# A change to a kernel

A Trainium2 kernel in raw Bass. Each change is traced through the code before it is run; then its result is given, and at the end why.

## The inputs

The reference program's inputs, by name, type and shape:

~~~text
x: float32 [8, 256, 160]
ctx_768: float32 [8, 512, 96]
L0_xattn_Wq: float32 [160, 160]
L0_xattn_Wk: float32 [96, 160]
L0_xattn_Wv: float32 [96, 160]
L0_xattn_Wq_ca: float32 [4, 160]
L0_xattn_Wk_ca: float32 [96, 160]
L0_xattn_Wv_ca: float32 [96, 160]
L0_xattn_Wout: float32 [160, 160]
L0_xattn_b_out: float32 [160]
L1_xattn_g1: float32 [160]
L1_xattn_be1: float32 [160]
L1_xattn_wq1: float32 [160, 1280]
L1_xattn_wk1: float32 [160, 1280]
L1_xattn_wv1: float32 [160, 1280]
L1_xattn_wo1: float32 [1280, 160]
L1_xattn_bo1: float32 [160]
L1_xattn_g2: float32 [160]
L1_xattn_be2: float32 [160]
L1_xattn_wq2: float32 [160, 1280]
L1_xattn_wk2: float32 [96, 1280]
L1_xattn_wv2: float32 [96, 1280]
L1_xattn_wo2: float32 [1280, 160]
L1_xattn_bo2: float32 [160]
L1_xattn_g3: float32 [160]
L1_xattn_be3: float32 [160]
L1_xattn_w_ff1: float32 [160, 1280]
L1_xattn_b_ff1: float32 [1280]
L1_xattn_w_ff2: float32 [640, 160]
L1_xattn_b_ff2: float32 [160]
~~~

## The kernel

This version passes the check below. Parts that the changes do not touch are left out, as marked.

~~~python
import math
from contextlib import ExitStack
import numpy as np
import concourse.bass as bass
from concourse import mybir
F32 = mybir.dt.float32
F32R = mybir.dt.float32r
BF16 = mybir.dt.bfloat16
F16 = mybir.dt.float16
ACT = mybir.ActivationFunctionType
ALU = mybir.AluOpType
AX = mybir.AxisListType
P = 128
NB, SEQ, HID = 8, 256, 160
QT = SEQ // P
NT = NB * QT
HA, HB = P, HID - P
REP = P // HB
CTX, CDIM = 512, 96
HEADS, DH = 20, 64
# ... lines 21 to 25 left out
DV = DH + 1
# ... lines 27 to 30 left out
class Ring:
# ... lines 32 to 36 left out
    def count(self, kind, period, pos, which=None):
# ... lines 38 to 50 left out
    def read(self, kind, period, key):
        return self.count(kind, period, self.keys[kind].index(key) + 1, False)
# ... lines 53 to 60 left out
        for before in self.BEFORE[kind]:
# ... lines 62 to 80 left out
def load_stacked(engine, out, w, semaphore):
    engine.dma_start(out, w[HA:HID, :][None, :, :].to_broadcast([REP, HB, w.shape[1]])).then_inc(semaphore, 16)
VECTORS = 5
def load_vectors(engine, g, be, bo, gain, shift, bo_row, semaphore):
    for out, v in ((gain, g), (shift, be)):
        column = v.rearrange("(p a) -> p a", a=1)
        engine.dma_start(out[:, 0:1], column[0:HA, :]).then_inc(semaphore, 16)
        load_stacked(engine, out[:, 1:2], column, semaphore)
    engine.dma_start(bo_row[:, :], bo.rearrange("(a n) -> a n", a=1).to_broadcast([P, HID])).then_inc(semaphore, 16)
class SelfWeights:
    PIECES = (("q", "a"), ("q", "b"), ("k", "a"), ("k", "b"), ("v", "a"), ("v", "b"), ("o", "a"))
    def __init__(self, nc, stack, dram):
        def sb(what, shape, dt):
            return stack.enter_context(nc.sbuf_tensor(f"sw_{what}", shape, dt))
# ... lines 95 to 106 left out
    def allocate_raw(self, stack):
        raw = stack.enter_context(self.nc.sbuf_tensor("sw_raw", [P, 2 * INNER], F32))
# ... lines 109 to 115 left out
    def load_pair(self, engine, n):
# ... lines 117 to 121 left out
        engine.dma_start(self.raw["a"], d["w" + "qkv"[n]][0:HA, :]).then_inc(self.loaded[0], 16)
        load_stacked(engine, self.raw["b"], d["w" + "qkv"[n]], self.loaded[1])
    def operands(self, n):
# ... lines 125 to 129 left out
        high, low, stacked = (t[:, :] for t in {"q": self.q, "k": self.k, "v": self.v}[w])
        return (raw, high, low, rows) if part == "a" else (raw, stacked, stacked, rows)
    def high(self, engine, n):
# ... lines 133 to 135 left out
        self.nc.scalar.copy(high, raw).then_inc(self.rounded, 1)
    def low(self, engine, n):
        engine.wait_ge(self.rounded, n + 1)
        raw, high, low, rows = self.operands(n)
        self.nc.gpsimd.tensor_tensor(low[rows], raw[rows], high[rows], ALU.subtract).then_inc(self.split, 1)
        engine.wait_ge(self.split, n + 1)
class CrossWeights:
    PIECES = 4
    def __init__(self, nc, stack, dram):
        def sb(what, shape, dt=F32R):
            return stack.enter_context(nc.sbuf_tensor(f"cw_{what}", shape, dt, side="right"))
# ... lines 147 to 157 left out
    def allocate_raw(self, stack):
        self.raw = [stack.enter_context(self.nc.sbuf_tensor(f"cw_raw{i}", [P, INNER], F32)) for i in range(2)]
    def load(self, engine):
        d = self.dram
        engine.dma_start(self.raw[0][:, :], d["wq"][0:HA, :]).then_inc(self.loaded[0], 16)
# ... lines 163 to 168 left out
    def split_piece(self, engine, n):
        rows = (slice(0, P), slice(0, P), slice(0, CDIM), slice(0, CDIM))[n]
        low_rows = slice(P // 2, P) if n == 1 else rows
        high = (self.q[0], self.q[2], self.k[0], self.v[0])[n]
        low = (self.q[1], self.q[2], self.k[1], self.v[1])[n]
# ... lines 174 to 178 left out
        self.nc.gpsimd.tensor_tensor(low[low_rows, :], raw[low_rows, :], high[low_rows, :], ALU.subtract).then_inc(self.split, 1)
        engine.wait_ge(self.split, n + 1)
class LateRaw:
    def __init__(self, nc, stack, dram):
        self.dram = dram
        raw = stack.enter_context(nc.sbuf_tensor("lr_raw", [P, 4 * DFF], F32, side="right"))
        self.wo_h = stack.enter_context(nc.sbuf_tensor("lr_wo_h", [P, NCH, HID], BF16, side="right"))
        self.wo_l = stack.enter_context(nc.sbuf_tensor("lr_wo_l", [P, NCH, HID], F16, side="right"))
        self.gain, self.shift = (stack.enter_context(nc.sbuf_tensor(f"lr_{what}", [P, 2], F32, side="right")) for what in ("gain", "shift"))
        self.b1_col = stack.enter_context(nc.sbuf_tensor("lr_b1_col", [P, 2 * DFF // P], F32, side="right"))
# ... lines 189 to 196 left out
    def load_first(self, engine):
        w1 = self.dram["w1"]
        engine.dma_start(self.first_a, w1[0:HA, :]).then_inc(self.loaded, 16)
# ... lines 200 to 205 left out
def attention(nc, name, cross, x, ident, ctx_dram, weights, background):
# ... lines 207 to 210 left out
    MAX, MT, SCORE, WEIGH = 2, 3, 4, 5
    KEPT = 4
    def kept(parity, p):
        return (p + PAIRS % KEPT * parity) % KEPT
    SCALE = float(DH) ** -0.5
# ... lines 216 to 221 left out
    def extras(kind, s):
        out = []
        has_prev, has_nxt, has_cur = kind != "first", kind in ("first", "steady"), kind != "tail"
        if has_prev and s in (2, 3, 5):
            out.append(("ot", "prev", (s + 3) // 2))
        if cross and has_nxt and s == 4:
            out.append(("ctx", "nxt", 0))
        if has_nxt and s == 4:
            out.append(("ln", "nxt", 0))
        if has_prev and s in (6, 7):
            out.append(("out", "prev", s - 6))
        if has_cur and s in (8, 9):
            out.append(("ot", "cur", s - 8))
        out += [("v", "nxt", v) for v in (VALUES[0].get(s, ()) if has_nxt else ())]
        out += [("v", "cur", v) for v in (VALUES[1].get(s, ()) if has_cur else ())]
        return out
    def items(kind, s):
        cur, more = kind != "tail", extras(kind, s)
        last = ROUNDS - 1
        out = []
        if (s >= MT and cur) or (s < MT and kind != "first"):
            out.append((0, ("mt", s)))
# ... lines 244 to 261 left out
    ring = Ring(all_keys, NB, ("mt",))
    PRE = sum(key[1] == "pre" for key in ring.keys["first"])
    def projected_by(kind, s, period):
        key = ("kproj" if cross else "proj", (s - MAX) % PAIRS)
        if s >= MAX:
            return ring.read(kind, period, key)
        return ring.read("last", NB - 1, key) if kind == "tail" else ring.read("steady", period - 1, key)
    def before(s, d, cur, prev):
        if s >= d:
            return cur and (cur, s - d)
        return prev and (prev, s - d + PAIRS)
    stack = ExitStack()
    with stack:
        def sb(what, shape, dt):
            return stack.enter_context(nc.sbuf_tensor(f"{name}_{what}", shape, dt))
        def bank(what, n=1):
            return stack.enter_context(nc.psum_tensor(f"{name}_{what}", [P, n * 512], F32))
        def sem(what):
            return stack.enter_context(nc.semaphore(f"{name}_{what}"))
        wq, wk, wv = weights.q, weights.k, weights.v
        wo_h, wo_l = (background.wo_h, background.wo_l) if cross else (weights.wo_h, weights.wo_l)
        gain, shift, bo_row = weights.gain, weights.shift, weights.bo_row
# ... lines 284 to 289 stand in the diff
        ident_b = sb("ident_b", [P, P], BF16)
        xn = sb("xn", [P, QT, 2, P], F32)
        stats = sb("stats", [P, QT, 6], F32)
        mean_var = sb("mean_var", [P, QT, 2], F32)
        var_eps = sb("var_eps", [P, QT], F32)
        rstd = sb("rstd", [P, QT], F32)
        ln_t = sb("ln_t", [P, 2, SEQ], F32)
        ln_h = [sb(f"ln_h{i}", [P, 2, SEQ], F32R) for i in range(2)]
# ... lines 298 to 318 left out
        score_bank = bank("score", 2)
# ... lines 320 to 327 left out
        filled = sem("filled")
        emptied = sem("emptied")
        shifted = sem("shifted")
        stats_ready = sem("stats_ready")
# ... lines 332 to 339 stand in the diff
        max_filled = sem("max_filled")
        max_read = sem("max_read")
        max_hi = sem("max_hi")
        max_split = sem("max_split")
# ... lines 344 to 367 left out
            background.load_first(sp)
        @block.gpsimd
        def _(pool):
            def inverse_root(b):
# ... lines 372 to 378 stand in the diff
                pool.wait_ge(wo_hi, 1)
                nc.gpsimd.tensor_tensor(wo_l[:, :, :], background.wo, wo_h[:, :, :], ALU.subtract).then_inc(wo_split, 1)
            def split_maxima(batch, p):
                b, _ = batch
# ... lines 383 to 387 left out
            def slot(kind, s, cur, prev, nxt):
                if s == 2 and nxt is not None:
                    inverse_root(nxt[0])
                if s == 4 and prev is not None:
                    rows = x[:, bass.ds(prev[0] * QT, QT), :]
                    nc.gpsimd.tensor_tensor(rows, rows, bo_row[:, None, :].to_broadcast([P, QT, HID]), ALU.add).then_inc(x_bo_ready, 1)
                for r in range(ROUNDS):
                    if r == ROUNDS - 1 and (work := before(s, MAX, cur, prev)) is not None:
                        split_maxima(*work)
                    if (work := before(s, SCORE, cur, prev)) is not None:
                        (b, _), p = work
# ... lines 399 to 402 left out
                                                whole.bitcast(BF16)[:, 1::2], ALU.subtract).then_inc(probs_split, 1)
                if kind == "first":
                    if not cross and s < background.PIECES:
                        background.split_piece(pool, s)
# ... lines 407 to 412 stand in the diff
            nc.gpsimd.memset(minus[:, :], -1.0)
            nc.gpsimd.tensor_copy(ident_b[:, :], ident[:, :])
            nc.gpsimd.memset(maxima[:, :, :, :, :], 0.0)
            for i in range(2):
                ins = nc.gpsimd.memset(v_h[i][:, :, :, DH:DV], 1.0)
            ins.then_inc(consts, 1)
            periods(pool, slot)
        @block.scalar
        def _(act):
            def ln_transposed(kind, period, key, b):
                act.wait_ge(filled, ring.number(kind, period, key) + 1)
                bank_ = shared[ring.bank(kind, key)]
# ... lines 425 to 430 stand in the diff
                if what == "ln":
                    ln_transposed(kind, period, key, b)
                    return
                if what == "out":
                    return
                act.wait_ge(filled, ring.number(kind, period, key) + 1)
                bank_ = shared[ring.bank(kind, key)]
                if what == "ctx":
                    nc.scalar.copy(ctx_h[parity][:, :], bank_[0:CDIM, :]).then_inc(ctx_hi, 1)
                elif what == "v":
                    t, n = VU[i]
                    at, width = VN[n]
                    nc.scalar.copy(v_h[parity][:, t, at // DH:(at + width) // DH, 0:DH],
                                   bank_[:, 0:width].rearrange("p (h d) -> p h d", d=DH)).then_inc(v_hi, 1)
                elif what == "ot":
                    nc.scalar.copy(attn_th[:, 2 * i:2 * i + 2, :],
                                   bank_[:, :].rearrange("p (k q) -> p k q", k=2)).then_inc(attn_hi, 1)
            def projected(kind, s, cur, key):
                b, parity = cur
                act.wait_ge(filled, ring.number(kind, b, key) + 1)
                after(act, scored, b * RB + (s - KEPT + 1) * ROUNDS)
                at, width = (SEQ, KD) if key[0] == "kproj" else (0, SEQ if cross else SEQ + KD)
                nc.scalar.copy(qk_h[:, kept(parity, s), at:at + width], shared[ring.bank(kind, key)][:, 0:width]).then_inc(qk_hi, 1)
            def turn_shift(kind, period, key, work):
                act.wait_ge(filled, ring.number(kind, period, key) + 1)
                nc.scalar.copy(turned[:, work[1] % 2, :], shared[ring.bank(kind, key)][:, 0:SEQ]).then_inc(shifted, 1)
            def slot(kind, s, cur, prev, nxt):
                period = cur[0] if cur is not None else NB
                for r in range(ROUNDS):
                    if (work := before(s, SCORE, cur, prev)) is not None:
                        (b, _), p = work
                        n = p * ROUNDS + r
                        act.wait_ge(scored, b * RB + n + 1)
                        after(act, pv_done, b * PAIRS + p - 1)
                        nc.scalar.activation(probs[:, n % PR, :, :].rearrange("p j k -> p (j k)"), score_bank[:, :], ACT.Exp,
                                             scale=SCALE).then_inc(exped, 1)
                    for at, key in items(kind, s):
                        if at != r or key[0] == "weigh":
                            continue
                        if key[0] == "mt":
                            turn_shift(kind, period, key, before(s, MT, cur, prev))
                        elif key[0] in ("proj", "kproj"):
# ... lines 473 to 478 stand in the diff
        @block.vector
        def _(dve):
            def statistics(b):
                for t in range(QT):
                    nc.vector.bn_stats(stats[:, t, :], x[:, b * QT + t, :]).then_inc(stats_ready, 1)
                dve.wait_ge(stats_ready, b * QT + QT)
                nc.vector.tensor_copy(stats_seen[:, :], stats[:, :, 0])
# ... lines 486 to 514 stand in the diff
                                            ALU.subtract).then_inc(emptied, 1)
                elif what == "v":
                    t, n = VU[i]
                    at, width = VN[n]
# ... lines 519 to 528 left out
                elif what == "out":
                    dve.wait_ge(x_bo_ready, b + 1)
                    dve.wait_ge(filled, ring.number(kind, period, key) + 1)
                    row = x[:, b * QT + i, :]
                    nc.vector.tensor_tensor(row, bank_[:, 0:HID], row, ALU.add).then_inc(emptied, 1)
            def projected(kind, s, cur, key):
# ... lines 535 to 538 left out
                nc.vector.tensor_tensor(qk_l[:, kept(parity, s), at:at + width], shared[ring.bank(kind, key)][:, 0:width],
                                        qk_h[:, kept(parity, s), at:at + width], ALU.subtract).then_inc(emptied, 1)
            def slot(kind, s, cur, prev, nxt):
                period = cur[0] if cur is not None else NB
                for r in range(ROUNDS):
                    if (work := before(s, MAX, cur, prev)) is not None:
                        (b, _), p = work
                        dve.wait_ge(max_filled, b * RB + p * ROUNDS + r + 1)
                        if cross:
                            out, scores = top[:, p % 2, r, :], max_bank[:, :].rearrange("p (j k) -> p j k", j=2)
                        else:
# ... lines 550 to 557 stand in the diff
                        if key[0] in ("proj", "kproj"):
                            projected(kind, s, cur, key)
                        else:
                            extra(kind, period, key, {"cur": cur, "prev": prev, "nxt": nxt}[key[1]])
                if s == 1 and nxt is not None:
                    statistics(nxt[0])
                if (work := before(s, WEIGH, cur, prev)) is not None:
                    (b, parity), p = work
                    dve.wait_ge(pv_done, b * PAIRS + p + 1)
                    sums = pv_bank[:, 0:4 * DV].rearrange("p (g d) -> p g d", d=DV)
                    nc.vector.reciprocal(recip[:, :], sums[:, :, DH]).then_inc(recip_ready, 1)
                    dve.wait_ge(recip_ready, b * PAIRS + p + 1)
                    out = attn[:, :, kept(parity, p), :].rearrange("p t (h d) -> p h t d", h=2)
# ... lines 571 to 578 stand in the diff
            periods(dve, slot)
        @block.tensor
        def _(pe):
            def claim(kind, period, key):
                by_vector, by_scalar = ring.free(kind, period, key)
                after(pe, emptied, by_vector)
                after(pe, shifted, by_scalar)
                return shared[ring.bank(kind, key)]
            def extra(kind, period, key, batch):
                b, parity = batch
                what, _, i = key
                h, low = ln_h[parity], ln_l[parity]
# ... lines 591 to 595 left out
                elif what == "ln":
                    pe.wait_ge(xn_ready, b + 1)
                    bank_ = claim(kind, period, key)
                    for c in range(2):
                        for t in range(QT):
                            mm = nc.tensor.transpose(bank_[:, c * SEQ + t * P:c * SEQ + (t + 1) * P], xn[:, t, c, :], ident[:, :])
                elif what == "v":
# ... lines 603 to 606 left out
                    if cross:
                        if i == 0:
                            pe.wait_ge(emptied, ring.read(kind, period, ("ctx", key[1], 0)))
                        passes = [(ctx_h[parity][:, tok], wv[0][:, col]), (ctx_l[parity][:, tok], wv[0][:, col]),
                                  (ctx_h[parity][:, tok], wv[1][:, col])]
                    else:
                        if i == 0:
                            pe.wait_ge(ln_ready, b + 1)
                        passes = [(h[:, 0, tok], wv[0][:, col]), (low[:, tok], wv[0][:, col]),
# ... lines 616 to 625 left out
                elif what == "out":
                    bank_ = claim(kind, period, key)
                    if i == 0:
                        pe.wait_ge(emptied, ring.read(kind, period, ("ot", "prev", 4)))
# ... lines 630 to 635 left out
            def queries(out, h, low, w, col):
                for n, (lhs, rhs) in enumerate(((w[0], h[:, 0, :]), (w[0], low[:, :]), (w[1], h[:, 0, :]), (w[2], h[:, 1, :]))):
                    mm = nc.tensor.matmul(out, lhs[:, col], rhs, start=n == 0, stop=n == 3)
                return mm
            def project(kind, s, cur, key):
# ... lines 641 to 647 left out
                else:
                    if s == 0:
                        pe.wait_ge(ln_ready, b + 1)
                    mm = queries(bank_[:, 0:SEQ], ln_h[parity], ln_l[parity], wq, col)
                    if not cross:
                        mm = queries(bank_[:, SEQ:2 * SEQ], ln_h[parity], ln_l[parity], wk, col)
                mm.then_inc(filled, 1)
            def find_max(kind, s, r, work, period):
                (b, parity), p = work
# ... lines 657 to 670 left out
            def less_max(r, work):
                (b, parity), p = work
# ... lines 673 to 675 left out
                for j, half in enumerate(HALF):
                    nc.tensor.matmul(score_bank[:, j * 512:(j + 1) * 512].rearrange("p (c q) -> p c q", c=2), minus[half, :],
                                     turned[half, p % 2, None, :].to_broadcast([DH, 2, SEQ]), start=True, stop=False)
            def score(r, work):
                (b, parity), p = work
                at = kept(parity, p)
                for c in range(2):
                    keys = slice(SEQ + (2 * r + c) * P, SEQ + (2 * r + c + 1) * P)
                    for m, (ks, qs) in enumerate(((qk_h, qk_h), (qk_h, qk_l), (qk_l, qk_h))):
                        for j, half in enumerate(HALF):
                            mm = nc.tensor.matmul(score_bank[:, j * 512 + c * SEQ:j * 512 + (c + 1) * SEQ], ks[half, at, keys],
                                                  qs[half, at, 0:SEQ], start=False, stop=c == 1 and m == 2)
                mm.then_inc(scored, 1)
            def weigh(kind, s, group, work):
                (b, parity), p = work
                j, t = group // QT, group % QT
                if group == 0:
                    pe.wait_ge(probs_split, b * RB + (p + 1) * ROUNDS)
                    after(pe, attn_ready, b * PAIRS + p)
                    if p == 0:
                        pe.wait_ge(emptied, ring.read(kind, b, ("v", "cur", len(VU) - 1)))
# ... lines 697 to 707 left out
                    mm.then_inc(pv_done, 1)
            def slot(kind, s, cur, prev, nxt):
                period = cur[0] if cur is not None else NB
                for r in range(ROUNDS):
                    if (work := before(s, SCORE, cur, prev)) is not None:
                        less_max(r, work)
                    if (work := before(s, MAX, cur, prev)) is not None:
                        find_max(kind, s, r, work, period)
                    if (work := before(s, SCORE, cur, prev)) is not None:
                        score(r, work)
                    for at, key in items(kind, s):
                        if at != r:
                            continue
                        if key[0] == "mt":
                            (b, _), p = before(s, MT, cur, prev)
                            bank_ = claim(kind, period, key)
# ... lines 724 to 728 left out
                        elif key[0] == "weigh":
                            weigh(kind, s, key[1], before(s, WEIGH, cur, prev))
                        elif key[0] in ("proj", "kproj"):
                            project(kind, s, cur, key)
                        else:
                            extra(kind, period, key, {"cur": cur, "prev": prev, "nxt": nxt}[key[1]])
                if cross and kind == "first" and s == PAIRS - 1:
                    pe.wait_ge(wo_split, 1)
            for key in ring.keys["first"][:PRE]:
# ... lines 738 to 740 left out
def feed_forward(nc, x, ident, w2, raw, out_dram):
    name = "ff"
    FCH = DFF // P
    stack = ExitStack()
    with stack:
        def sb(what, shape, dt):
            return stack.enter_context(nc.sbuf_tensor(f"{name}_{what}", shape, dt))
        def bank(what):
            return stack.enter_context(nc.psum_tensor(f"{name}_{what}", [P, 512], F32))
        def sem(what):
            return stack.enter_context(nc.semaphore(f"{name}_{what}"))
# ... lines 752 to 758 left out
        low_rows = sb("low_rows", [P, 1], F32)
        stats_seen = sb("stats_seen", [P, QT], F32)
        xn = sb("xn", [P, QT, 2, P], F32)
        stats = sb("stats", [P, QT, 6], F32)
        mean_var = sb("mean_var", [P, QT, 2], F32)
        var_eps = sb("var_eps", [P, QT], F32)
        rstd = sb("rstd", [P, QT], F32)
        ln_t = sb("ln_t", [P, 2, SEQ], F32)
        ln_h = [sb(f"ln_h{i}", [P, 2, SEQ], F32R) for i in range(2)]
# ... lines 768 to 784 left out
        rstd_ready = sem("rstd_ready")
        xn_ready = sem("xn_ready")
        turned = sem("turned")
        ln_hi = sem("ln_hi")
        ln_ready = sem("ln_ready")
# ... lines 790 to 808 left out
        def _(sp):
            sp.dma_start(raw_2[:, :, :], w2.rearrange("(k p) n -> p k n", p=P)).then_inc(second, 16)
            def period(cur, prev, nxt, third):
                if prev is None:
                    return
                b, parity = prev
# ... lines 815 to 820 left out
        def _(pool):
            def inverse_root(b):
                pool.wait_ge(var_ready, b + 1)
                nc.gpsimd.tensor_tensor(var_eps[:, :], mean_var[:, :, 1], eps[:, :], ALU.add).then_inc(var_eps_ready, 1)
                pool.wait_ge(var_eps_ready, b + 1)
                nc.gpsimd.tensor_tensor(rstd[:, :], var_eps[:, :], half_neg[:, :], ALU.pow).then_inc(rstd_ready, 1)
            def low(b, parity, j):
# ... lines 828 to 830 left out
            def period(cur, prev, nxt, third):
                if prev is not None:
                    b = prev[0]
                    rows = x[:, bass.ds(b * QT, QT), :]
                    nc.gpsimd.tensor_tensor(rows, rows, b2_row[:, None, :].to_broadcast([P, QT, HID]), ALU.add).then_inc(x_b2_ready, 1)
# ... lines 836 to 849 left out
        def _(act):
            def ln_transposed(b, parity):
                act.wait_ge(turned, b + 1)
                after(act, ln_ready, b)
                for c in range(2):
                    nc.scalar.activation(ln_t[:, c, :], ln_bank[:, c * SEQ:(c + 1) * SEQ], ACT.Identity,
                                         bias=shift[:, c:c + 1], scale=gain[:, c:c + 1]).then_inc(ln_hi, 1)
                act.wait_ge(ln_hi, b * 3 + 2)
                nc.scalar.copy(ln_h[parity][:, :, :], ln_t[:, :, :]).then_inc(ln_hi, 1)
            def gate(b, j):
                act.wait_ge(hid_filled, b * FCH + j + 1)
                nc.scalar.activation(gated[:, j, :], hid_bank[j][:, SEQ:2 * SEQ], ACT.Gelu_apprx_tanh,
                                     bias=b1_col[:, FCH + j:FCH + j + 1]).then_inc(gelu_ready, 1)
            def high(b, parity, j):
                act.wait_ge(hid_ready, b * FCH + j + 1)
                nc.scalar.copy(hid_h[parity][:, j, :], hid[:, j, :]).then_inc(hid_hi, 1)
# ... lines 866 to 876 left out
            nc.scalar.copy(w1_h[:, :], raw_1a[:, :]).then_inc(rounded, 1)
            nc.scalar.copy(w1_s[:, :], raw_1b[:, :]).then_inc(rounded, 1)
# ... lines 879 to 881 left out
        def _(dve):
            half = slice(P // 2, P)
            def statistics(b):
# ... lines 885 to 888 left out
                for t in range(QT):
                    ins = nc.vector.bn_aggr(mean_var[:, t, :], stats[:, t, :])
                ins.then_inc(var_ready, 1)
            def normalise(b):
                dve.wait_ge(rstd_ready, b + 1)
                after(dve, turned, b)
                for t in range(QT):
                    row = x[:, b * QT + t, :]
                    nc.vector.tensor_scalar(xn[:, t, 0, :], row[:, 0:HA], mean_var[:, t, 0:1], rstd[:, t:t + 1],
                                            ALU.subtract, ALU.mult)
                    ins = nc.vector.tensor_scalar(xn[:, t, 1, :].rearrange("p (r f) -> p r f", r=REP),
                                                  row[:, None, HA:HID].to_broadcast([P, REP, HB]),
                                                  mean_var[:, t, 0:1], rstd[:, t:t + 1], ALU.subtract, ALU.mult)
                ins.then_inc(xn_ready, 1)
            def ln_parts(b, parity):
                h, low = ln_h[parity], ln_l[parity]
                dve.wait_ge(ln_hi, b * 3 + 3)
                nc.vector.tensor_tensor(low[:, :], ln_t[:, 0, :], h[:, 0, :], ALU.subtract)
                nc.vector.scalar_tensor_tensor(h[:, 1, :], h[:, 1, :], low_rows[:, 0:1], ln_t[:, 1, :],
                                               ALU.mult, ALU.add).then_inc(ln_ready, 1)
            def result(b, t):
                dve.wait_ge(x_b2_ready, b + 1)
                dve.wait_ge(out_filled, b * QT + t + 1)
                row = x[:, b * QT + t, :]
                nc.vector.tensor_tensor(row, out_bank[t][:, 0:HID], row, ALU.add).then_inc(part_ready, 1)
                dve.wait_ge(part_ready, b * QT + t + 1)
                nc.vector.tensor_tensor(row, out_bank[t][:, HID:2 * HID], row, ALU.add).then_inc(y_ready, 1)
            def period(cur, prev, nxt, third):
                for j in range(FCH):
                    if cur is not None:
# ... lines 919 to 921 left out
                        nc.vector.scalar_tensor_tensor(hid[:, j, :], hid_bank[j][:, 0:SEQ], b1_col[:, j:j + 1],
                                                       gated[:, j, :], ALU.add, ALU.mult).then_inc(hid_ready, 1)
# ... lines 924 to 948 left out
        def _(pe):
            def turn(b):
                pe.wait_ge(xn_ready, b + 1)
# ... lines 952 to 956 left out
            def hidden(b, parity, j):
                after(pe, hid_ready, (b - 1) * FCH + j + 1)
                h, low = ln_h[parity], ln_l[parity]
# ... lines 960 to 979 left out
            def period(cur, prev, nxt, third):
                for j in range(FCH):
                    if cur is not None:
                        if j == 0:
                            pe.wait_ge(ln_ready, cur[0] + 1)
# ... lines 985 to 992 left out
AH, AD, APAD = 8, 20, 32
APAIRS = AH // 2
TOK = 4
# ... lines 996 to 1024 left out
class Order:
# ... lines 1026 to 1037 left out
    def read(self, key):
        n = self.place[key]
        return n + 1 - self.by_scalar[n]
# ... lines 1041 to 1047 left out
def adapter(nc, x, x_dram, const, ident_tile, shapes, ctx_dram, l0, self_weights):
# ... lines 1049 to 1052 left out
    MAX, MT, SCORE, WEIGH = 2, 3, 4, 5
    KEPT = 4
# ... lines 1055 to 1057 left out
    SCALE = float(AD) ** -0.5
# ... lines 1059 to 1066 left out
    def items(g):
        out = []
        def add(step, what, offset, *n):
# ... lines 1070 to 1113 left out
    with stack:
        def sb(what, shape, dt):
            return stack.enter_context(nc.sbuf_tensor(f"{name}_{what}", shape, dt))
        def bank(what, n=1):
            return stack.enter_context(nc.psum_tensor(f"{name}_{what}", [P, n * 512], F32))
        def sem(what):
            return stack.enter_context(nc.semaphore(f"{name}_{what}"))
# ... lines 1121 to 1212 left out
        emptied = sem("emptied")
# ... lines 1214 to 1247 left out
        def _(sp):
            def rows(b):
                sp.dma_start(ctx_rows[b % 2][:, :, :], ctx_dram[b, :, :].rearrange("(t p) c -> p t c", p=P)).then_inc(rows_in[b % 2], 16)
            def last_columns(b):
                for t in range(QT):
                    sp.dma_start(x_last[b % 2][:, t, :].rearrange("p (r f) -> p r f", r=REP),
                                 x_dram[b, t * P:(t + 1) * P, None, HA:HID].to_broadcast([P, REP, HB])).then_inc(last_in[b % 2], 16)
# ... lines 1255 to 1259 left out
            sp.dma_start(raw_q[:, 1, :], w_last[None, :, :].to_broadcast([REP, HB, HID])).then_inc(proj_in, 16)
# ... lines 1261 to 1263 left out
            sp.dma_start(raw_qca[:, HID:].rearrange("p (r f) -> p r f", r=REP - 1),
                         l0["Wq_ca"][:, None, HA:HID].to_broadcast([TOK, REP - 1, HB])).then_inc(first_in, 16)
            sp.dma_start(raw_kca, l0["Wk_ca"]).then_inc(branch_in, 16)
            for b in range(NB):
                sp.dma_start(c_rep[:, b, :], ctx_dram[b, KEYS:CTX, :][None, :, :].to_broadcast([3 * AH, TOK, CDIM])).then_inc(tokens_in, 16)
# ... lines 1269 to 1288 left out
        def _(pool):
# ... lines 1290 to 1308 left out
            def mask_tokens(b):
                after(pool, q_scored, (b - 1) * 2)
                nc.gpsimd.tensor_tensor(c_m[b % 2][0:3 * HT, :, :], c_s[:, b, None, :].to_broadcast([3 * HT, AH, CDIM]),
                                        const["ht_mask"][0:3 * HT, :, None].to_broadcast([3 * HT, AH, CDIM]),
                                        ALU.mult).then_inc(cm_ready, 1)
            def slot(g):
# ... lines 1315 to 1318 left out
                if (b := batch(g, 8)) is not None:
# ... lines 1320 to 1322 left out
                    nc.gpsimd.tensor_tensor(rows, rows, bo_row[:, None, :].to_broadcast([P, QT, HID]), ALU.add).then_inc(x_bo_ready, 1)
# ... lines 1324 to 1338 left out
                if g in PIECE:
                    pool.wait_ge(probs_split, issued(g, SCORE))
# ... lines 1341 to 1345 left out
        def _(act):
# ... lines 1347 to 1349 left out
            nc.scalar.copy(thrice(wk_h, slice(0, CDIM)), once(raw_k[:, :])).then_inc(rounded, 1)
            act.wait_ge(zeroed, 3)
            nc.scalar.copy(thrice(wq_h, whole), once(raw_q[:, 0, :])).then_inc(rounded, 1)
            nc.scalar.copy(thrice(wq_s, whole), once(raw_q[:, 1, :])).then_inc(rounded, 1)
            def extra(key):
# ... lines 1355 to 1360 left out
                if what == "mt":
                    for half in HALF:
                        row = slice(half.start, half.start + 1)
                        ins = nc.scalar.copy(q_s[row, b % KEPT, :], bank_[row, 0:SEQ])
                    ins.then_inc(turned, 1)
                elif what == "q":
                    nc.scalar.copy(q_t[:, :], bank_[:, 0:SEQ]).then_inc(qk_hi, 1)
                elif what == "k":
                    nc.scalar.copy(k_t[:, :], bank_[:, 0:KEYS]).then_inc(qk_hi, 1)
                elif what == "x":
                    nc.scalar.copy(x_h[j][:, :, :], bank_[:, :].rearrange("p (c q) -> p c q", c=2)).then_inc(x_hi, 1)
                elif what == "ctx":
                    nc.scalar.copy(ctx_h[j][0:CDIM, :], bank_[0:CDIM, :]).then_inc(ctx_hi, 1)
                elif what == "v":
                    for c in range(2):
                        ins = nc.scalar.copy(v_h[j][:, 2 * key[2] + c, :, 0:AD], bank_[:, c * SEQ:(c + 1) * SEQ].rearrange(
                            "p (h d) -> p h d", d=APAD)[:, :, 0:AD])
                    ins.then_inc(v_hi, 1)
                elif what == "ot":
                    nc.scalar.copy(attn_th[:, :], bank_[:, 0:SEQ])
                    nc.scalar.copy(attn_tb[0:HB, :], bank_[0:HB, SEQ:2 * SEQ]).then_inc(attn_hi, 1)
                elif what == "rows":
                    after(act, q_scored, (b - 1) * 2)
                    nc.scalar.copy(r_s[j][0:3 * HT, :], bank_[0:3 * HT, 0:SEQ]).then_inc(r_hi, 1)
                elif what == "d1":
                    nc.scalar.copy(hs1_t[:, 0, :], bank_[:, 0:CDIM])
                    nc.scalar.copy(hs1_t[0:HB, 1, :], bank_[0:HB, CDIM:2 * CDIM]).then_inc(turned, 1)
                elif what == "e1":
                    rows = slice(b % 4 * HT, (b % 4 + 1) * HT)
                    nc.scalar.copy(p2_t[rows, :], bank_[0:HT, 0:CDIM]).then_inc(turned, 1)
                elif what == "e3":
                    nc.scalar.copy(branch[:, j, 0, :], bank_[0:CDIM, 0:HID]).then_inc(branch_hi, 1)
            def slot(g):
                for step in range(ROUNDS):
                    if (p := pair(g, SCORE)) is not None:
                        n = p * ROUNDS + step
                        if n == 0:
                            act.wait_ge(emptied, order.read(("vo",)))
                        act.wait_ge(scored, n + 1)
                        after(act, pv_done, p - 1)
                        nc.scalar.activation(probs[:, n % PR, :, :].rearrange("p j k -> p (j k)"), score_bank[:, :], ACT.Exp,
                                             scale=SCALE).then_inc(exped, 1)
                    for at, key in items(g):
                        if at != step or key[0] in SETUP or key[0] in ("weigh", "top", "qw"):
                            continue
                        if key[0] == "s2":
                            act.wait_ge(emptied, order.read(("d2", key[1])))
                            nc.scalar.activation(p2[:, :, :], s2[:, :, :], ACT.Exp, scale=SCALE).then_inc(exp2, 1)
                        elif key[0] == "xv":
                            if key[1] > 0:
                                act.wait_ge(filled, order.filled(("qw", key[1] - 1)))
                            nc.scalar.copy(xv_h[:, :, :, 0:AD], tokens(key[1])).then_inc(xv_hi, 1)
                        elif key[0] == "qs":
# ... lines 1414 to 1417 left out
                            nc.scalar.activation(probs_q[:, t, 0:AH * CDIM].rearrange("p (j k) -> p j k", j=2),
                                                 score_bank[:, :].rearrange("p (j k) -> p j k", j=2)[:, :, 0:APAIRS * CDIM],
                                                 ACT.Exp, scale=SCALE).then_inc(q_exped, 1)
# ... lines 1421 to 1430 left out
            pad_heads(nc.scalar.copy, wk_pad, raw_kca).then_inc(padded, 1)
            act.wait_ge(out_in, OUT_LOADS * 16)
            act.wait_ge(zeroed, 8)
            nc.scalar.copy(wv_h[:, :, 0:AD], raw_v[:, :].rearrange("p (h d) -> p h d", d=AD)).then_inc(rounded, 1)
# ... lines 1435 to 1439 left out
        def _(dve):
# ... lines 1441 to 1454 left out
            def extra(key):
# ... lines 1456 to 1473 left out
                elif what == "v":
                    dve.wait_ge(v_hi, b * 2 + key[2] + 1)
                    for c in range(2):
                        ins = nc.vector.tensor_tensor(v_l[j][:, 2 * key[2] + c, :, :], bank_[:, c * SEQ:(c + 1) * SEQ].rearrange(
# ... lines 1478 to 1483 left out
                elif what == "out":
# ... lines 1485 to 1487 left out
                    row = x[:, b * QT + t, :]
# ... lines 1489 to 1523 left out
            def set_up(key):
# ... lines 1525 to 1535 left out
                elif what == "g2":
                    for c, rows in enumerate((P, HB)):
                        ins = nc.vector.tensor_copy(g2[0:rows, c, :, :].rearrange("p b (h t) -> p b h t", t=TOK),
                                                    bank_[0:rows, c * SEQ:(c + 1) * SEQ].rearrange("p (h b t) -> p b h t", h=AH, b=NB))
                    ins.then_inc(emptied, 1)
                elif what == "vt":
                    for c, rows in enumerate((P, HB)):
                        mask = const["feature_a" if c == 0 else "feature_b"]
                        ins = nc.vector.tensor_tensor(v2_t[0:rows, c, :].rearrange("p (b h t) -> p b h t", b=NB, h=AH),
# ... lines 1545 to 1549 left out
            def diagonal():
                dve.wait_ge(emptied, order.read(("wt",)))
                dve.wait_ge(zeroed, 6)
                for c, m in enumerate(("feature_a", "feature_b")):
                    for r in range(3):
                        ins = nc.vector.tensor_tensor(diag[:, c, r, :].rearrange("p (h t) -> p h t", t=TOK),
# ... lines 1556 to 1617 left out
        def _(pe):
# ... lines 1619 to 1624 left out
            def extra(key):
# ... lines 1626 to 1645 left out
                elif what == "v":
# ... lines 1647 to 1649 left out
                    for c in range(2):
                        t = key[2] * 2 + c
                        tok, out = slice(t * P, (t + 1) * P), bank_[:, c * SEQ:(c + 1) * SEQ]
                        high, low = (w[:, :, :].rearrange("p h d -> p (h d)") for w in (wv_h, wv_l))
# ... lines 1654 to 1783 left out
            def score(g, step, p):
                at, n = p % KEPT, p * ROUNDS + step
                if step == 0:
                    pe.wait_ge(turned, order.turned(("mt", p)))
                    after(pe, q_exped, extra_fills(g, 4))
                after(pe, exped, n)
                for c in range(2):
                    for j, half in enumerate(HALF):
                        mm = nc.tensor.matmul(score_bank[:, j * 512 + c * SEQ:j * 512 + (c + 1) * SEQ],
                                              k_s[half, at, (2 * step + c) * P:(2 * step + c + 1) * P], q_s[half, at, :],
                                              start=True, stop=True)
                mm.then_inc(scored, 1)
# ... lines 1796 to 1889 left out
                def sb(what, shape, dt=F32):
                    return adapter_stack.enter_context(nc.sbuf_tensor(what, shape, dt))
# ... lines 1892 to 1912 left out
~~~

## The check

Each version is built for the chip and then run in the instruction-level simulator with its race detector on. The run must end, and the outputs must be finite and agree with the reference within bounds. A version can fail by a data race, a semaphore race, a deadlock, NaN or inf, wrong values, a read of memory that it has not written, or a refusal by the build. The simulator fills memory that was never written with NaN and refuses most reads of bytes that still belong to an earlier tile.

## Change 1, to the kernel above

~~~diff
--- before.py
+++ after.py
@@ -284,6 +284,10 @@
         if not cross:
             background.allocate_raw(stack)
         half_neg = sb("half_neg", [P, QT], F32)
+        neg = sb("neg", [P, QT], F32)
+        neg_mean = sb("neg_mean", [P, QT], F32)
+        offset = sb("offset", [P, QT], F32)
+        low_rows = sb("low_rows", [P, 1], F32)
         eps = sb("eps", [P, QT], F32)
         stats_seen = sb("stats_seen", [P, QT], F32)
         minus = sb("minus", [P, P], BF16)
@@ -332,8 +336,10 @@
         var_ready = sem("var_ready")
         var_eps_ready = sem("var_eps_ready")
         rstd_ready = sem("rstd_ready")
+        offset_ready = sem("offset_ready")
         xn_ready = sem("xn_ready")
         lnt_ready = sem("lnt_ready")
+        ln_hi = sem("ln_hi")
         ln_ready = sem("ln_ready")
         v_hi = sem("v_hi")
         qk_hi = sem("qk_hi")
@@ -372,7 +378,10 @@
                 pool.wait_ge(var_ready, b + 1)
                 nc.gpsimd.tensor_tensor(var_eps[:, :], mean_var[:, :, 1], eps[:, :], ALU.add).then_inc(var_eps_ready, 1)
                 pool.wait_ge(var_eps_ready, b + 1)
+                nc.gpsimd.tensor_tensor(neg_mean[:, :], mean_var[:, :, 0], neg[:, :], ALU.mult)
                 nc.gpsimd.tensor_tensor(rstd[:, :], var_eps[:, :], half_neg[:, :], ALU.pow).then_inc(rstd_ready, 1)
+                pool.wait_ge(rstd_ready, b + 1)
+                nc.gpsimd.tensor_tensor(offset[:, :], neg_mean[:, :], rstd[:, :], ALU.mult).then_inc(offset_ready, 1)
             def split_wo():
                 pool.wait_ge(background.wo_in, 16)
                 nc.gpsimd.tensor_copy(wo_h[:, :, :], background.wo).then_inc(wo_hi, 1)
@@ -407,6 +416,7 @@
                     if cross and s == 2:
                         split_wo()
             nc.gpsimd.memset(half_neg[:, :], -0.5)
+            nc.gpsimd.memset(neg[:, :], -1.0)
             nc.gpsimd.memset(eps[:, :], EPS).then_inc(filler, 1)
             pool.wait_ge(filler, 1)
             inverse_root(0)
@@ -425,6 +435,16 @@
                 nc.scalar.activation(ln_t[:, 0, :], bank_[:, 0:SEQ], ACT.Identity, bias=shift[:, 0:1], scale=gain[:, 0:1])
                 nc.scalar.activation(ln_t[:, 1, :], bank_[:, SEQ:2 * SEQ], ACT.Identity, bias=shift[:, 1:2],
                                      scale=gain[:, 1:2]).then_inc(lnt_ready, 1)
+                act.wait_ge(lnt_ready, b + 1)
+                nc.scalar.copy(ln_h[b % 2][:, :, :], ln_t[:, :, :]).then_inc(ln_hi, 1)
+            def normalise(b):
+                act.wait_ge(offset_ready, b + 1)
+                for t in range(QT):
+                    row, scaled = x[:, b * QT + t, :], dict(bias=offset[:, t:t + 1], scale=rstd[:, t:t + 1])
+                    nc.scalar.activation(xn[:, t, 0, :], row[:, 0:HA], ACT.Identity, **scaled)
+                    ins = nc.scalar.activation(xn[:, t, 1, :].rearrange("p (r f) -> p r f", r=REP),
+                                               row[:, None, HA:HID].to_broadcast([P, REP, HB]), ACT.Identity, **scaled)
+                ins.then_inc(xn_ready, 1)
             def extra(kind, period, key, batch):
                 b, parity = batch
                 what, _, i = key
@@ -473,6 +493,9 @@
                             projected(kind, s, cur, key)
                         else:
                             extra(kind, period, key, {"cur": cur, "prev": prev, "nxt": nxt}[key[1]])
+                    if s == 3 and r == 0 and nxt is not None:
+                        normalise(nxt[0])
+            normalise(0)
             for key in ring.keys["first"][:PRE]:
                 extra("first", 0, key, (0, 0))
             periods(act, slot)
@@ -486,29 +509,16 @@
                 for t in range(QT):
                     ins = nc.vector.bn_aggr(mean_var[:, t, :], stats[:, t, :])
                 ins.then_inc(var_ready, 1)
-            def normalise(b):
-                dve.wait_ge(rstd_ready, b + 1)
-                for t in range(QT):
-                    row = x[:, b * QT + t, :]
-                    nc.vector.tensor_scalar(xn[:, t, 0, :], row[:, 0:HA], mean_var[:, t, 0:1], rstd[:, t:t + 1],
-                                            ALU.subtract, ALU.mult)
-                    ins = nc.vector.tensor_scalar(xn[:, t, 1, :].rearrange("p (r f) -> p r f", r=REP),
-                                                  row[:, None, HA:HID].to_broadcast([P, REP, HB]),
-                                                  mean_var[:, t, 0:1], rstd[:, t:t + 1], ALU.subtract, ALU.mult)
-                ins.then_inc(xn_ready, 1)
             def extra(kind, period, key, batch):
                 b, parity = batch
                 what, _, i = key
                 bank_ = shared[ring.bank(kind, key)]
                 if what == "ln":
                     h, low = ln_h[parity], ln_l[parity]
-                    dve.wait_ge(lnt_ready, b + 1)
-                    nc.vector.tensor_copy(h[:, :, :], ln_t[:, :, :]).then_inc(emptied, 1)
-                    dve.wait_ge(emptied, ring.read(kind, period, key))
-                    nc.vector.tensor_tensor(low[:, :], ln_t[:, 0, :], h[:, 0, :], ALU.subtract)
-                    nc.vector.tensor_tensor(h[HB:2 * HB, 1, :], ln_t[HB:2 * HB, 1, :], h[HB:2 * HB, 1, :], ALU.subtract)
-                    nc.vector.tensor_tensor(h[3 * HB:P, 1, :], ln_t[3 * HB:P, 1, :], h[3 * HB:P, 1, :],
-                                            ALU.subtract).then_inc(ln_ready, 1)
+                    dve.wait_ge(ln_hi, b + 1)
+                    nc.vector.tensor_tensor(low[:, :], ln_t[:, 0, :], h[:, 0, :], ALU.subtract).then_inc(emptied, 1)
+                    nc.vector.scalar_tensor_tensor(h[:, 1, :], h[:, 1, :], low_rows[:, 0:1], ln_t[:, 1, :],
+                                                   ALU.mult, ALU.add).then_inc(ln_ready, 1)
                 elif what == "ctx":
                     dve.wait_ge(ctx_hi, b + 1)
                     nc.vector.tensor_tensor(ctx_l[parity][:, :], bank_[0:CDIM, :], ctx_h[parity][:, :],
@@ -550,8 +560,6 @@
                             out = top[:, p % 2, :, :].rearrange("p t j -> p j t")
                             scores = max_bank[:, :].rearrange("p (j t k) -> p j t k", j=2, t=QT)
                         nc.vector.reduce_max(out, scores, AX.X).then_inc(max_read, 1)
-                    if s == 3 and r == 0 and nxt is not None:
-                        normalise(nxt[0])
                     for at, key in items(kind, s):
                         if at != r or key[0] in ("weigh", "mt"):
                             continue
@@ -571,8 +579,9 @@
                     nc.vector.tensor_tensor(out, pv_bank[:, 0:4 * DV].rearrange("p (h t d) -> p h t d", h=2, t=QT)[:, :, :, 0:DH],
                                             recip[:, :].rearrange("p (h t) -> p h t", h=2)[:, :, :, None].to_broadcast([P, 2, QT, DH]),
                                             ALU.mult).then_inc(attn_ready, 1)
+            for n in range(REP):
+                nc.vector.memset(low_rows[n * HB:(n + 1) * HB, :], -1.0 * (n % 2))
             statistics(0)
-            normalise(0)
             for key in ring.keys["first"][:PRE]:
                 extra("first", 0, key, (0, 0))
             dve.wait_ge(consts, 1)
~~~

### Trace

1. Hunks in order.
 - Four F32 buffers per attention: `neg`, `neg_mean`, `offset` as [P, QT], and `low_rows` as [P, 1].
 - Two semaphores, `offset_ready` and `ln_hi`.
 - Pool: `inverse_root` gains two multiplies, one self-wait and an increment.
 - Pool: a memset of `neg`.
 - Scalar: `ln_transposed` gains a wait on `lnt_ready` and a copy into `ln_h[b % 2]`; `normalise` arrives here.
 - Scalar: calls at s == 3, r == 0 and before the PRE keys.
 - Vector: loses `normalise`; "ln" becomes two instructions waiting on `ln_hi`.
 - Vector: its s == 3 call goes.
 - Vector: four memsets of `low_rows`, and `normalise(0)` goes.

2. Allocation. The new data is 28 bytes per partition plus padding; the total cannot be formed, so no sum is made. The names carry the `{name}_` prefix, so `ff_low_rows` in `feed_forward` does not clash. Two more semaphores are taken per call and released with the stack.

3. Does `neg` hold -1 before it is read? `memset(neg)` precedes `memset(eps).then_inc(filler, 1)`, then `pool.wait_ge(filler, 1)`, then `inverse_root(0)`. The PSUM page of the Trainium skill states that the GpSimd queue is strict FIFO, while the GPSIMD page warns that separate Q7 cores are not held together. Each core covers its own 16 partitions. Every operand of these instructions is row-for-row, so no core reads what another wrote. The `eps` increment comes when all cores have finished it, hence after `neg`.

4. Is `neg_mean` finished when `offset` reads it? `neg_mean` has no increment; `rstd` follows with `then_inc(rstd_ready, 1)`, and `pool.wait_ge(rstd_ready, b + 1)` comes before `offset`. For b = 0 the wait is 1, for b = 7 it is 8, one increment per batch. By step 3's FIFO on each core, `neg_mean` is done when `rstd` is. All operands are SBUF F32, legal for Pool. Arithmetic: offset = -mean * rstd, so Identity(x * rstd + offset) = (x - mean) * rstd, as before up to rounding.

5. Who waits on what the moved `normalise` reads? Scalar waits `offset_ready >= b + 1`. That follows `offset`, hence `rstd`, hence `var_ready`, hence Vector's `bn_stats` of the same x rows. Whatever Vector could safely read of x, Scalar can too. `scale` and `bias` are [P, 1] SBUF pointers, as `gain` and `shift` already are in `ln_t`. The broadcast input and the `(r f)` output are [P, 4, 32] on both sides; REP = 128 // 32 = 4.

6. Can Pool overwrite `rstd` or `offset` for batch b+1 while Scalar still reads batch b? Take b = 1: `normalise(1)` runs in period 0, s = 3. Batch 2's `inverse_root` runs in period 1, s = 2, after `var_ready >= 3`. Vector gives that after `statistics(2)`, at s = 1 of period 1. Vector's "ln" of batch 1, at s = 4 of period 0, waited `ln_hi >= 2`. Scalar gives `ln_hi` only after `filled` of that ln, which PE gives after `xn_ready >= 2`, incremented by the last activation of `normalise(1)`. ScalarE is strict FIFO, so all four activations are done. For b = 0 the same chain goes through PRE; for b = 7 no successor exists. The same chain orders Pool's reads of `mean_var` before Vector's next `bn_aggr`.

7. Is `xn` overwritten while PE still transposes the earlier batch? Scalar's `ln_transposed` for batch b waited `filled` for that ln, whose transposes had read `xn`; `normalise(b + 1)` comes later on Scalar's queue. PE's matmuls complete in order, so all four transposes are over.

8. Is `ln_t` safe? `ln_transposed` has only the `filled` wait before writing `ln_t`; the removed Vector `normalise` formerly tied `xn_ready` to Vector's earlier reads. The new route: Vector's "ln" for batch b reads `ln_t` in `tensor_tensor` and `scalar_tensor_tensor`, then issues `statistics(b + 1)`. `stats_ready` and `var_ready` follow on a strict FIFO engine. `var_ready >= b + 2` gates Pool, `offset_ready >= b + 2` gates Scalar's `normalise(b + 1)`, which precedes `ln_transposed(b + 1)`. For b = 0: PRE ln, then `statistics(1)` at s = 1. For b = 6: ln in period 5, `statistics(7)` in period 6. The lost tie is replaced.

9. Does Scalar's new write of `ln_h[b % 2]` race with PE reading batch b-2? That write happens in period b-1, s = 4. PE's readers in period b-2 are `queries` for the proj keys and, in self attention, the "v" passes. Scalar's `projected` waits `filled` for each proj key, and its "v" branch waits `filled` for each v key, all earlier on its queue. Vector's write of `h` for batch b-2 preceded `ln_ready`, which PE waited on ahead of those reads. Vector's writes to `low` and `h` follow `ln_hi`, thus inherit the order.

10. Is Scalar's copy itself ordered? It reads `ln_t` after `lnt_ready >= b + 1`, given by the second activation; the first is ahead of it in FIFO. One increment per batch, batches 0 to 7. Vector waits `ln_hi >= b + 1`, also one per batch.

11. `emptied` is counted by `ring`. Before, the copy gave one increment per ln; now `low` gives one. The removed `wait_ge(emptied, ring.read(...))` protected a Vector-to-Vector dependence that no longer exists, since Scalar writes `h`. By the time of that increment Scalar has read the bank, so `claim` stays sound.

12. Are the values of `h[:, 1, :]` right? `low_rows` is -0.0 on partitions 0-31 and 64-95, -1 on 32-63 and 96-127. h * -1 + ln_t is the remainder formerly written at `HB:2 * HB` and `3 * HB:P`. h * 0 + ln_t, written to F32R, is the rounded high part again. `feed_forward` prints the same formula. `low` reads chunk 0 only, so the in-place update of chunk 1 does not disturb it.

13. Is `low_rows` written before its read? The four memsets start at partitions 0, 32, 64, 96 and precede `statistics(0)`, whose `bn_stats` increment `stats_ready` and whose `wait_ge(stats_ready, 2)` follows. FIFO puts the memsets before that. The vector page's warning about a stale per-partition scalar concerns adjacent instructions; a wait and many instructions lie between. The two SBUF tensors and the scalar start at partition 0, so the quadrant hang does not arise.

14. Deadlock at start: Scalar's `normalise(0)` needs `offset_ready` 1, Pool needs `var_ready` 1, and Vector's `statistics(0)` needs none of them. In a period, Scalar at s = 3, r = 0 needs Pool's beginning of s = 2, which needs Vector's end of s = 1. Printed Pool and Vector work before those points depends on Scalar slots no later than s = 2. PE waits `xn_ready` only at the ln key, s = 4. No cycle appears.

15. Pool's `rows` add at s = 4 changes batch prev, whose `normalise` ran two periods earlier. The chain in step 6 orders it through the intervening `var_ready`; for the tail, Pool's `var_ready >= 8` wait in period 6 came after `ln_hi` of batch 6, while batch 7's normalise reaches Pool through ln, proj and score work. That closes too.

16. Weighing: no fault was found. The riskiest access is Scalar's rewrite of `ln_t`, closed by `act.wait_ge(offset_ready, b + 1)` through `var_ready`. Left-out lines, such as unseen waits on `lnt_ready`, remain the small doubt. The forecast is a pass.

Verdict before the run: it passes the check (chance of passing: 90 in 100).

### Result

The version passed the check. It also gave the right result on a Trainium2 chip.

## Why change 1 passed

A near version failed with a data race:

~~~text
RaceCondition: Single-core race (core 0)
READ(self_low_rows) without proper synchronization with prior op WRITE(self_low_rows) which is DVE instruction #436, but this READ is only synchronized with DVE instructions through #435.
Prior Instruction I-7305 : DVE Memset out=[dt.float32@self_low_rows_set:[[1, 32], [1, 1]]] mode=Const constant=0 
[cut]
~~~

From that version to this one:

~~~diff
--- before.py
+++ after.py
@@ -488,6 +488,4 @@
                         if at != r or key[0] == "weigh":
                             continue
-                        if key[0] == "mt" and s == 3 and nxt is not None:
-                            normalise(nxt[0])
                         if key[0] == "mt":
                             turn_shift(kind, period, key, before(s, MT, cur, prev))
@@ -496,4 +494,6 @@
                         else:
                             extra(kind, period, key, {"cur": cur, "prev": prev, "nxt": nxt}[key[1]])
+                    if s == 3 and r == 0 and nxt is not None:
+                        normalise(nxt[0])
             normalise(0)
             for key in ring.keys["first"][:PRE]:
@@ -580,9 +580,7 @@
                                             recip[:, :].rearrange("p (h t) -> p h t", h=2)[:, :, :, None].to_broadcast([P, 2, QT, DH]),
                                             ALU.mult).then_inc(attn_ready, 1)
+            for n in range(REP):
+                nc.vector.memset(low_rows[n * HB:(n + 1) * HB, :], -1.0 * (n % 2))
             statistics(0)
-            nc.vector.memset(low_rows[0:HB, :], 0.0)
-            nc.vector.memset(low_rows[HB:2 * HB, :], -1.0)
-            nc.vector.memset(low_rows[2 * HB:3 * HB, :], 0.0)
-            nc.vector.memset(low_rows[3 * HB:P, :], -1.0)
             for key in ring.keys["first"][:PRE]:
                 extra("first", 0, key, (0, 0))
@@ -723,8 +721,8 @@
                     if (work := before(s, SCORE, cur, prev)) is not None:
                         less_max(r, work)
+                    if (work := before(s, MAX, cur, prev)) is not None:
+                        find_max(kind, s, r, work, period)
                     if (work := before(s, SCORE, cur, prev)) is not None:
                         score(r, work)
-                    if (work := before(s, MAX, cur, prev)) is not None:
-                        find_max(kind, s, r, work, period)
                     for at, key in items(kind, s):
                         if at != r:
~~~

The most exposed access is Vector's read of `low_rows[:, 0:1]` in `scalar_tensor_tensor`. The memsets that write it carry no `then_inc`, and the reader runs on the same engine. The vector page of the Trainium skill reports stale reads between two consecutive instructions of that engine with no semaphore between them, and says that one intervening instruction also removes them. The race detector is stricter and asks for a semaphore even here, with four instructions between: the read is "only synchronized with DVE instructions through #435", while the memset is #436.

In the near version the memsets stood after `statistics(0)`. The last increment before them was `ins.then_inc(var_ready, 1)` on `bn_aggr`, so #435 is likely that instruction. From it runs the chain `offset_ready`, `xn_ready`, `filled`, `lnt_ready`, `ln_hi` to the reader's `dve.wait_ge(ln_hi, b + 1)`. That chain covers #435 and nothing after it.

Here the loop `for n in range(REP):` puts all four memsets ahead of `statistics(0)`. Its `bn_stats` increments, `dve.wait_ge(stats_ready, b * QT + QT)` (2 for batch 0) and the `var_ready` chain therefore come after the memsets on an in-order queue. Any later wait on that chain covers them.

The trace in hindsight. The forecast was right. Step 13 decided it: it placed the memsets before `statistics(0)` and named the wait on `stats_ready` at 2, the ordering that the near version lacked.
Step 14 is false in "PE waits `xn_ready` only at the ln key, s = 4": batch 0 is never `nxt`, so its ln is among the PRE keys, before any slot. The no-cycle result stands.
Step 14's dependence of Pool and Vector on Scalar slots, and step 15's "through ln, proj and score work", rested partly on left-out lines. The passing run settles both for the simulator, along with the unseen `lnt_ready` waits of step 16; the chip run gave the right result.

To carry over. When a constant written once on Vector without an increment becomes a later Vector operand, check that the write stands before an incrementing compute instruction (not a nop) of Vector whose semaphore chain the reader waits on, or that an explicit drain of Vector stands between the two; being earlier on the same queue is not enough.
